# A change to a kernel

A Trainium2 kernel in raw Bass. Each change is traced through the code before it is run; then its result is given, and at the end why.

## The inputs

The reference program's inputs, by name, type and shape:

~~~text
x: float32 [16, 256, 256]
ctx_1024: float32 [16, 256, 256]
mask_BxSxS2_fk0: float32 [16, 256, 256]
L0_xattn_Wq: float32 [256, 256]
L0_xattn_bq: float32 [256]
L0_xattn_Wk: float32 [256, 256]
L0_xattn_bk: float32 [256]
L0_xattn_Wv: float32 [256, 256]
L0_xattn_bv: float32 [256]
L0_xattn_Wo: float32 [256, 256]
L0_xattn_bo: float32 [256]
L0_xattn_Wg: float32 [256, 256]
L0_xattn_bg: float32 [256]
L0_xattn_W1: float32 [1024, 256]
L0_xattn_b1: float32 [1024]
L0_xattn_W2: float32 [256, 1024]
L0_xattn_b2: float32 [256]
L0_xattn_g1: float32 [256]
L0_xattn_be1: float32 [256]
L0_xattn_g2: float32 [256]
L0_xattn_be2: float32 [256]
L1_xattn_ln1_s: float32 [256]
L1_xattn_ln1_b: float32 [256]
L1_xattn_sa_wq: float32 [256, 256]
L1_xattn_sa_wk: float32 [256, 256]
L1_xattn_sa_wv: float32 [256, 256]
L1_xattn_sa_wo: float32 [256, 256]
L1_xattn_ln2_s: float32 [256]
L1_xattn_ln2_b: float32 [256]
L1_xattn_ca_wq: float32 [256, 256]
L1_xattn_ca_wk: float32 [256, 256]
L1_xattn_ca_wv: float32 [256, 256]
L1_xattn_ca_wo: float32 [256, 256]
L1_xattn_ln3_s: float32 [256]
L1_xattn_ln3_b: float32 [256]
L1_xattn_mlp_w1: float32 [256, 1024]
L1_xattn_mlp_b1: float32 [1024]
L1_xattn_mlp_w2: float32 [1024, 256]
L1_xattn_mlp_b2: float32 [256]
~~~

## The kernel

This version passes the check below. Parts that the changes do not touch are left out, as marked.

~~~python
from contextlib import ExitStack
import concourse.bass as bass
from concourse import mybir
F32 = mybir.dt.float32
F32R = mybir.dt.float32r
BF16 = mybir.dt.bfloat16
ALU = mybir.AluOpType
ACT = mybir.ActivationFunctionType
AX_X = mybir.AxisListType.X
P = 128
B, S, D = 16, 256, 256
H, HD = 16, 16
FF = 1024
KC = D // P
TT = S // P
FT = FF // P
CH = 4
BLK = 32
NPASS = 3
MLP = (0, 2)
KEYED = (1, 2)
ALL = (0, 1, 2)
NTASK = NPASS * B
Q_PARTS = (0, 0, 1, 1, 0, 2)
K_PARTS = (0, 1, 0, 1, 2, 0)
NBLK = len(Q_PARTS)
ROWS = NBLK * HD
NSPLIT = 3
TOP = CH * NSPLIT
VW = HD + 1
HEAD = tuple(8 * (c // 2) + 2 * j + c % 2 for c in range(CH) for j in range(CH))
LN_EPS = (1e-5, 1e-6, 1e-6)
MASKED = 1e9
HUGE = 3e38
WQ, WK, WV, WO, WG = range(5)
C_LN, C_LN2, C_BQ, C_BK, C_B1, NCOL = 0, 12, 20, 22, 24, 40
R_BV, R_BO, R_BG, R_B2, NROW = 0, 1, 2, 3, 5
UNITS = (("a", 0, (WQ, WK, WV)), ("a", 0, (WO, WG)), ("w1", 0, ()), ("w2", 0, ()),
         ("a", 1, (WQ, WK, WV)), ("a", 1, (WO,)), ("w1", 1, ()), ("w2", 1, ()),
         ("a", 2, (WQ, WK, WV)), ("a", 2, (WO,)))
LAG = 3
T_LAG, E_LAG = 6, 7
PV_LAG = (8, 11, 11)
V_AT = 10
UNIT_AT = {(-2, 14): (0,), (-1, 13): (1,), (0, 3): (2,), (0, 12): (3,),
           (14, 12): (4,), (16, 13): (5,), (17, 9): (6,), (17, 14): (7,), (30, 12): (8,), (32, 13): (9,)}
UNIT_LOAD_AT = {(-2, 2): 0, (-1, 0): 1, (-1, 14): 2, (0, 5): 3, (1, 0): 4, (15, 0): 5, (17, 1): 6, (17, 11): 7,
                (18 - 1, 15): 8, (31, 0): 9}
UNIT_QKV, UNIT_O = {0: 0, 1: 4, 2: 8}, {0: 1, 1: 5, 2: 9}
GATE_AT, W2_AT = 12, (11, 12, 14)
O_AT = (13, 14, 13)
UNIT_W1, UNIT_W2 = {0: 2, 2: 6}, {0: 3, 2: 7}
class Task:
    def __init__(self, p, c, i=None):
        self.p, self.c, self.i, self.par = p, c, i, c % 2
        self.b = c if i is None else i * 2 + c
        self.first = i is None and c == 0
class Step:
    def __init__(self, s=None, p=0, j=0, i=None):
        self.s = s
        def at(off):
            if i is not None:
                return Task(p, 2 + j + off, i)
            return Task((s + off) // B, (s + off) % B) if 0 <= s + off < NTASK else None
        self.nxt2, self.nxt, self.cur = at(2), at(1), at(0)
        self.prev, self.old, self.older = at(-1), at(-2), at(-3)
def steps(eng, body):
    for s in range(-2, 2):
        body(Step(s))
    for p in range(NPASS):
        with eng.Fori(0, (B - 4) // 2) as i:
            for j in range(2):
                body(Step(p=p, j=j, i=i))
        for s in range(B * p + B - 2, B * p + B + 2):
            body(Step(s))
class Event:
    def __init__(self, sem, per=1, passes=ALL, credit=0):
        self.sem, self.per, self.passes, self.credit = sem, per, passes, credit
    def after(self, task, k=None):
        before = B * sum(q < task.p for q in self.passes)
        if task.p not in self.passes:
            return before * self.per + self.credit
        k = self.per if k is None else k
        const = (before + task.c) * self.per + k + self.credit
        return const if task.i is None else task.i * (2 * self.per) + const
class DmaEvent:
    def __init__(self, sems, dmas=1, passes=ALL, credit=0):
        self.sems, self.dmas, self.passes, self.credit = sems, dmas, passes, credit
    def of(self, task):
        return self.sems[task.par]
    def after(self, task):
        before = B * sum(q < task.p for q in self.passes)
        const = 16 * (self.dmas * ((before + task.c) // 2 + 1) + self.credit)
        return const if task.i is None else task.i * (16 * self.dmas) + const
def two_layers(nc, x, ctx, mask, wa, wm1, wm2, cols, rows, ident, out):
    with ExitStack() as es:
        def sb(name, shape, dt=F32):
            return es.enter_context(nc.sbuf_tensor(name, shape, dt))
        def sem(name):
            return es.enter_context(nc.semaphore(name))
        def ev(name, per=1, passes=ALL, credit=0):
            return Event(sem(name), per, passes, credit)
        def dev(name, dmas=1, passes=ALL, credit=0):
            return DmaEvent([sem(f"{name}_{i}") for i in range(2)], dmas, passes, credit)
# ... lines 105 to 109 left out
        cols_sb = sb("cols_sb", [P, NCOL])
# ... lines 111 to 116 left out
        tf_a, tf_b = sb("tf_a", [P, KC, S]), sb("tf_b", [P, KC, S])
        xt_hi, xt_lo = sb("xt_hi", [P, KC, S], F32R), sb("xt_lo", [P, KC, S], F32R)
        c_in = sb("c_in", [P, TT, D])
        ct_hl = sb("ct_hl", [P, 2, KC, S], F32R)
        ct_hi, ct_lo = ct_hl[:, 0], ct_hl[:, 1]
        q_f, k_f = sb("q_f", [P, KC, S]), sb("k_f", [P, KC, S])
        q_part, k_part = sb("q_part", [P, 3, KC, S], BF16), sb("k_part", [P, 3, KC, S], BF16)
# ... lines 124 to 127 left out
        top = sb("top", [P, 2, TT, CH])
        top_part = sb("top_part", [P, 2, TT, CH, NSPLIT], BF16)
        top_rest = sb("top_rest", [P, TT, CH])
        zeros = sb("zeros", [P, TT, CH])
# ... lines 132 to 143 left out
        x2t_hi, x2t_lo = sb("x2t_hi", [P, KC, S], F32R), sb("x2t_lo", [P, KC, S], F32R)
# ... lines 145 to 149 left out
        s_ps = es.enter_context(nc.psum_tensor("s_ps", [P, 2, 512], F32))
        t_ps = es.enter_context(nc.psum_tensor("t_ps", [P, 2, 512], F32))
        o_ps = es.enter_context(nc.psum_tensor("o_ps", [P, 512], F32))
        m_ps = es.enter_context(nc.psum_tensor("m_ps", [P, 512], F32))
        d_ps = es.enter_context(nc.psum_tensor("d_ps", [P, 2, 512], F32))
        x_mid = nc.dram_tensor("x_mid", (2, B, S, D), F32, kind="Internal").ap()
        ct_kept = nc.dram_tensor("ct_kept", (B, P, 2, KC, S), F32, kind="Internal").ap()
        parts = nc.dram_tensor("parts", (2, 2, 3, KC, HD, H // KC, S), BF16, kind="Internal").ap()
        def tokens(dram):
            return dram.rearrange("(t p) d -> p t d", p=P)
        passed = sem("passed")
# ... lines 161 to 163 left out
        ct_stored, ct_landed = dev("ct_stored", 1, (0,)), dev("ct_landed", 1, (2,))
        q_written, k_written = dev("q_written", KC), dev("k_written", KC)
        stacked, stored = dev("stacked", 2 * NBLK), dev("stored", credit=1)
        xt_mm, ct_mm, x2t_mm = ev("xt_mm"), ev("ct_mm", 1, (0,)), ev("x2t_mm", 1, MLP)
        q_mm, k_mm, v_mm = ev("q_mm"), ev("k_mm"), ev("v_mm")
        s_mm, t_mm, pv_mm = ev("s_mm", H), ev("t_mm", H, (0,)), ev("pv_mm", CH)
        top_mm, st_mm = ev("top_mm", CH, KEYED), ev("st_mm", H, KEYED)
        proj_mm = ev("proj_mm")
        w1_mm, w2_mm = ev("w1_mm", 4, MLP), ev("w2_mm", 1, MLP)
        xt_f, ct_f, x2t_f = ev("xt_f"), ev("ct_f", 1, (0,)), ev("x2t_f", 1, MLP)
        q_done, k_done = ev("q_done"), ev("k_done")
# ... lines 175 to 177 left out
        setup, chosen, zeroed = sem("setup"), sem("chosen"), sem("zeroed")
        causal_made, unit_hi, unit_lo = sem("causal_made"), sem("unit_hi"), sem("unit_lo")
        ln_stats, ln_mv, ln_ve, x_hat = ev("ln_stats"), ev("ln_mv"), ev("ln_ve"), ev("x_hat")
        ln2_stats, ln2_mv = ev("ln2_stats", 1, MLP), ev("ln2_mv", 1, MLP)
        ln2_ve, x2_hat_done = ev("ln2_ve", 1, MLP), ev("x2_hat_done", 1, MLP)
        xt_h, ct_h, x2t_h, ot_h = ev("xt_h"), ev("ct_h", 1, (0,)), ev("x2t_h", 1, MLP), ev("ot_h")
        q_p1, q_p2, k_p1, k_p2 = ev("q_p1"), ev("q_p2"), ev("k_p1"), ev("k_p2")
        v_done, u_done, pt_odd = ev("v_done"), ev("u_done", H), ev("pt_odd", H // 2, (0,))
        top_1, top_r, top_2, top_3 = (ev(f"top_{n}", CH, KEYED) for n in ("1", "r", "2", "3"))
        bias_done, rden_done, o_norm = ev("bias_done", 1, (0,)), ev("rden_done"), ev("o_norm")
# ... lines 188 to 193 left out
        def has(task, passes=ALL):
            return task is not None and task.p in passes
        def earlier_head(st, h, back):
            return (st.cur, h - back) if h >= back else (st.prev, h - back + H)
        def head_at(st, h, lag, passes):
            t, ht = earlier_head(st, h, lag)
            return (t, ht) if has(t, passes) else (None, 0)
        def chunk_at(st, h, back=0):
            for t, n in ((st.cur, h), (st.prev, h + H)):
                n -= (PV_LAG[t.p] if t else 0) + back
                if t and n % CH == 0 and 0 <= n < H:
                    return t, n // CH
            return None, 0
        def ring_free(eng, st, t, ht):
            back = (t, ht - 8) if ht >= 8 else (st.prev if t is st.cur else st.old, ht + 8)
            if back[0] and ht % CH < 2:
                eng.wait_ge(pv_mm.sem, pv_mm.after(back[0], back[1] // CH + 1))
# ... lines 211 to 239 left out
            def source(task):
                return x[task.b] if task.p == 0 else x_mid[task.p - 1, task.b]
# ... lines 242 to 333 left out
        def _(pe):
# ... lines 335 to 337 left out
            def product(dst, pairs, opens=True, closes=True):
                terms = [t for lh, ll, rh, rl in pairs for t in ((lh, rh), (lh, rl), (ll, rh))]
                for n, (lhs, rhs) in enumerate(terms):
                    last = mm(dst, lhs, rhs, start=(opens and n == 0), stop=(closes and n == len(terms) - 1))
                return last
            def flip(dst, src):
                for k in range(KC):
                    for t in range(TT):
                        last = nc.tensor.transpose(dst[:, k * S + t * P:k * S + (t + 1) * P],
                                                   src[:, t, k * P:(k + 1) * P], ident_sb[:, :])
                return last
            def features(bank, w, src_hi, src_lo):
                for m in range(KC):
                    c = slice(m * P, (m + 1) * P)
                    last = product(d_ps[:, bank, m * S:(m + 1) * S],
                                   [(w_hi[:, w, k, c], w_lo[:, w, k, c], src_hi[:, k, :], src_lo[:, k, :])
                                    for k in range(KC)])
                return last
            def bank_1_free(st):
                if st.nxt:
                    pe.wait_ge(v_done.sem, v_done.after(st.nxt))
                elif has(st.old, MLP):
                    pe.wait_ge(h_done.sem, h_done.after(st.old))
                else:
                    pe.wait_ge(x2_done.sem, x2_done.after(st.old))
            def by_token(bank, sources, opens=True, closes=True):
                for t in range(TT):
                    c = slice(t * P, (t + 1) * P)
                    last = product(d_ps[:, bank, t * D:(t + 1) * D],
                                   [(a_hi[:, k, c], a_lo[:, k, c], w_hi[:, w, k, :], w_lo[:, w, k, :])
                                    for a_hi, a_lo, w in sources for k in range(KC)],
                                   opens and t == 0, closes and t == TT - 1)
                return last
            def weights(task, units):
                if task.first:
                    pe.wait_ge(unit_hi, units[task.p] + 1)
                    pe.wait_ge(unit_lo, units[task.p] + 1)
# ... lines 375 to 386 left out
            def transposed_probs(t, h, st):
                pe.wait_ge(p_done.sem, p_done.after(t, h + 1))
                before, hb = (t, h - 2) if h >= 2 else (st.prev if t is st.cur else st.old, h + H - 2)
                if before and h % 2:
                    pe.wait_ge(pt_odd.sem, pt_odd.after(before, hb // 2 + 1))
                elif before:
                    pe.wait_ge(pt_even.sem, pt_even.after(before, hb // 2 + 1))
                for k in range(TT):
                    for q in range(TT):
                        c = k * S + q * P
                        last = nc.tensor.transpose(t_ps[:, h % 2, c:c + P],
                                                   prob[:, h % 4, q, k * P:(k + 1) * P], ident_sb[:, :])
                last.then_inc(t_mm.sem, 1)
            def top_rows(st, t, c):
                pe.wait_ge(top_3.sem, top_3.after(t, c + 1))
                before = st.prev if t is st.cur else st.old
                if c >= 2:
                    pe.wait_ge(o_done.sem, o_done.after(t, c - 1))
                else:
                    pe.wait_ge(o_done.sem, o_done.after(before, c + 3 if before.p else CH))
                for q in range(TT):
                    last = mm(o_ps[ROWS:ROWS + TOP, S + q * P:S + (q + 1) * P],
                              top_part[:, c % 2, q].rearrange("p j n -> p (j n)"), ident_bf[:, :],
                              start=True, stop=True, tile_position=(0, ROWS))
                last.then_inc(top_mm.sem, 1)
# ... lines 412 to 459 left out
            def slot(st, h):
                if has(st.cur):
                    scores(st, h)
                t, ht = head_at(st, h, LAG, (0,))
                if t:
                    transposed_probs(t, ht, st)
                t, ht = head_at(st, h, CH + 1, KEYED)
                if t and ht % CH == 0:
                    top_rows(st, t, ht // CH)
                if h == 1 and has(st.old, MLP):
# ... lines 470 to 474 left out
                    flip(m_ps, x2_hat).then_inc(x2t_mm.sem, 1)
                if h == 2 and has(st.nxt):
                    weights(st.nxt, UNIT_QKV)
                    pe.wait_ge(xt_h.sem, xt_h.after(st.nxt))
                    pe.wait_ge(xt_l.sem, xt_l.after(st.nxt))
                    if st.old:
                        pe.wait_ge(x2_done.sem, x2_done.after(st.old))
# ... lines 482 to 500 left out
                if 5 <= h <= 8 and has(st.old, MLP):
                    n = h - 5
                    if n == 0:
                        weights(st.old, UNIT_W1)
                        pe.wait_ge(x2t_h.sem, x2t_h.after(st.old))
                        pe.wait_ge(x2t_l.sem, x2t_l.after(st.old))
                        if st.nxt:
                            pe.wait_ge(k_done.sem, k_done.after(st.nxt))
# ... lines 509 to 528 left out
                    by_token(1, [(*kv, WV)]).then_inc(v_mm.sem, 1)
                if h == GATE_AT and has(st.prev, (0,)):
                    weights(st.prev, UNIT_O)
                    pe.wait_ge(ct_h.sem, ct_h.after(st.prev))
                    pe.wait_ge(ct_l.sem, ct_l.after(st.prev))
                    bank_1_free(st)
                    by_token(1, [(ct_hi, ct_lo, WG)], closes=False)
# ... lines 536 to 576 left out
        def _(act):
# ... lines 578 to 585 left out
            def probs(st, h):
                t = st.cur
                act.wait_ge(u_done.sem, u_done.after(t, h + 1))
                for q in range(TT):
                    last = nc.scalar.activation(prob[:, h % 4, q, :], prob[:, h % 4, q, :], ACT.Exp,
                                                bias=neg_max[:, h % 4, q:q + 1], scale=-1.0)
                last.then_inc(p_done.sem, 1)
            def keyed_probs(st, t, h):
                act.wait_ge(st_mm.sem, st_mm.after(t, h + 1))
                ring_free(act, st, t, h)
                n = 384 if t.p == 1 else 512
                nc.scalar.activation(prob_t[:, h % 8, 0:n], t_ps[:, h % 2, 0:n], ACT.Exp, scale=-1.0)\
                    .then_inc(e_done.sem, 1)
            def top_copies(t, c):
                act.wait_ge(top_mm.sem, top_mm.after(t, c + 1))
                first = HEAD[CH * c]
                rows = q_stack[ROWS:ROWS + TOP, t.par, first:first + 2 * CH - 1:2, :]
                nc.scalar.activation(rows, o_ps[ROWS:ROWS + TOP, S:2 * S].unsqueeze(1).to_broadcast([TOP, CH, S]),
                                     ACT.Copy).then_inc(top_row.sem, 1)
            def affine(dst, col_g, col_b, done):
                for k in range(KC):
                    last = nc.scalar.activation(dst[:, k, :], m_ps[:, k * S:(k + 1) * S], ACT.Identity,
                                                bias=cols_sb[:, col_b + k:col_b + k + 1],
                                                scale=cols_sb[:, col_g + k:col_g + k + 1])
                last.then_inc(done.sem, 1)
            def slot(st, h):
                t, ht = head_at(st, h, E_LAG, KEYED)
                if t:
                    keyed_probs(st, t, ht)
                t, ht = head_at(st, h, CH + 1, KEYED)
                if t and ht % CH == 0:
                    top_copies(t, ht // CH)
                if h == 2 and has(st.old, MLP):
                    act.wait_ge(x2t_mm.sem, x2t_mm.after(st.old))
                    if has(st.old, (0,)):
                        act.wait_ge(ct_h.sem, ct_h.after(st.old))
                        act.wait_ge(ct_l.sem, ct_l.after(st.old))
                    else:
                        act.wait_ge(x2t_l.sem, x2t_l.after(st.older if has(st.older, MLP) else Task(0, B - 1)))
                    c = C_LN2 + 4 * MLP.index(st.old.p)
                    affine(tf_b, c, c + 2, x2t_f)
                if h == 3 and has(st.nxt):
                    act.wait_ge(q_mm.sem, q_mm.after(st.nxt))
                    if st.cur:
                        act.wait_ge(q_p3.sem, q_p3.after(st.cur))
                    if st.nxt.p == 0:
                        for m in range(KC):
                            last = nc.scalar.activation(q_f[:, m, :], d_ps[:, 1, m * S:(m + 1) * S], ACT.Identity,
                                                        bias=cols_sb[:, C_BQ + m:C_BQ + m + 1], scale=-0.25)
                    else:
                        last = nc.scalar.activation(q_f[:, :, :], d_ps[:, 1, :].rearrange("p (m s) -> p m s", m=KC),
                                                    ACT.Copy, scale=-0.25)
                    last.then_inc(q_done.sem, 1)
                if h == 4 and has(st.nxt):
                    act.wait_ge(k_mm.sem, k_mm.after(st.nxt))
                    if st.cur:
                        act.wait_ge(k_p3.sem, k_p3.after(st.cur))
                    if st.nxt.p == 0:
                        for m in range(KC):
                            last = nc.scalar.activation(k_f[:, m, :], d_ps[:, 0, m * S:(m + 1) * S], ACT.Identity,
                                                        bias=cols_sb[:, C_BK + m:C_BK + m + 1])
                    else:
                        last = nc.scalar.activation(k_f[:, :, :], d_ps[:, 0, :].rearrange("p (m s) -> p m s", m=KC),
                                                    ACT.Copy)
                    last.then_inc(k_done.sem, 1)
                if h == 5 and has(st.prev, (0,)):
                    act.wait_ge(ct_mm.sem, ct_mm.after(st.prev))
                    if st.old:
                        act.wait_ge(x2t_h.sem, x2t_h.after(st.old))
                        act.wait_ge(x2t_l.sem, x2t_l.after(st.old))
                        act.wait_ge(ct_l.sem, ct_l.after(st.old))
                    nc.scalar.activation(tf_b[:, :, :], m_ps[:, :].rearrange("p (k s) -> p k s", k=KC), ACT.Copy)\
                        .then_inc(ct_f.sem, 1)
                if 6 <= h <= 9 and has(st.old, MLP):
                    n = h - 6
                    act.wait_ge(w1_mm.sem, w1_mm.after(st.old, n + 1))
# ... lines 662 to 669 left out
                if h == 14 and has(st.nxt2):
                    act.wait_ge(xt_mm.sem, xt_mm.after(st.nxt2))
                    if st.nxt:
                        act.wait_ge(xt_l.sem, xt_l.after(st.nxt))
                    c = C_LN + 4 * st.nxt2.p
                    affine(tf_a, c, c + 2, xt_f)
                t, ht = head_at(st, h, LAG, (0,))
                if t and ht % 2 == 0:
                    act.wait_ge(t_mm.sem, t_mm.after(t, ht + 1))
# ... lines 679 to 684 left out
        def _(dve):
# ... lines 686 to 691 left out
            v.tensor_copy(ident_bf[:, :], ident_sb[:, :]).then_inc(setup, 1)
            v.tensor_reduce(one_hot[ROWS:ROWS + TOP, :], ident_sb[ROWS:ROWS + TOP, ROWS:ROWS + TOP]
                            .rearrange("p (j n) -> p j n", n=NSPLIT), AX_X, ALU.add).then_inc(setup, 1)
            v.memset(zeros[:, :, :], 0.0).then_inc(zeroed, 1)
            dve.wait_ge(zeroed, 1)
            def score_guard(st, h):
                t = st.cur
                dve.wait_ge(s_mm.sem, s_mm.after(t, h + 1))
                if t.p == 2:
                    v.tensor_reduce(top[:, h // CH % 2, :, h % CH], s_ps[:, h % 2, :].rearrange("p (q k) -> p q k", q=TT),
                                    AX_X, ALU.min).then_inc(u_done.sem, 1)
                    return
                before, hb = earlier_head(st, h, 4)
                if has(before, (0,)):
                    dve.wait_ge(t_mm.sem, t_mm.after(before, hb + 1))
                if h == 0 and t.p == 0:
                    dve.wait_ge(bias_done.sem, bias_done.after(t))
                if h == 0 and t.first and t.p == 1:
                    dve.wait_ge(causal_made, 3)
                dve.sem_inc(passed, 1)
                for q in range(TT):
                    n = (q + 1) * P if t.p == 1 else S
                    bias = causal[:, q, 0:n] if t.p == 1 else bias_sb[:, t.par, q, 0:n]
                    least = top[:, h // CH % 2, q, h % CH:h % CH + 1] if t.p == 1 else neg_max[:, h % 4, q:q + 1]
                    last = v.tensor_tensor_reduce(prob[:, h % 4, q, 0:n], s_ps[:, h % 2, q * S:q * S + n], bias,
                                                  1.0, HUGE, ALU.add, ALU.min, least)
                last.then_inc(u_done.sem, 1)
            def top_split(st, t, c):
                dve.wait_ge(u_done.sem, u_done.after(t, CH * (c + 1)))
                before, cb = (t, c - 2) if c >= 2 else (st.prev if t is st.cur else st.old, c + 2)
                if has(before, KEYED):
                    dve.wait_ge(top_mm.sem, top_mm.after(before, cb + 1))
                src, part = top[:, c % 2], top_part[:, c % 2]
                v.tensor_tensor(part[:, :, :, 0], src, zeros[:, :, :], ALU.add).then_inc(top_1.sem, 1)
                dve.wait_ge(top_1.sem, top_1.after(t, c + 1))
                v.tensor_tensor(top_rest[:, :, :], src, part[:, :, :, 0], ALU.subtract).then_inc(top_r.sem, 1)
                dve.wait_ge(top_r.sem, top_r.after(t, c + 1))
                v.tensor_tensor(part[:, :, :, 1], top_rest[:, :, :], zeros[:, :, :], ALU.add).then_inc(top_2.sem, 1)
                dve.wait_ge(top_2.sem, top_2.after(t, c + 1))
                v.tensor_tensor(part[:, :, :, 2], top_rest[:, :, :], part[:, :, :, 1], ALU.subtract)\
                    .then_inc(top_3.sem, 1)
            def statistics(src, st_t, done):
                for t in range(TT):
                    last = v.bn_stats(st_t[:, t, :], src[:, t, :])
                last.then_inc(done.sem, 1)
# ... lines 737 to 744 left out
            def normalise(dst, src, mv_t, rstd_t, done):
                for t in range(TT):
                    last = v.tensor_scalar(dst[:, t, :], src[:, t, :], mv_t[:, t, 0:1], rstd_t[:, t:t + 1],
                                           ALU.subtract, ALU.mult)
                last.then_inc(done.sem, 1)
            def slot(st, h):
                t, ht = head_at(st, h, CH, KEYED)
                if t and ht % CH == 0:
                    top_split(st, t, ht // CH)
                if h == 9 and has(st.prev):
                    dve.wait_ge(o_done.sem, o_done.after(st.prev))
                    v.reciprocal(rden[:, :, :], o_q[:, :, :, HD]).then_inc(rden_done.sem, 1)
                    dve.wait_ge(rden_done.sem, rden_done.after(st.prev))
# ... lines 758 to 769 left out
                    if c == 0 and last:
                        dve.wait_ge(o_norm.sem, o_norm.after(last))
                    v.transpose(o_q[:, c].rearrange("p b w -> p (b w)"), o_ps[:, 0:S]).then_inc(o_done.sem, 1)
                if h == 10 and has(st.prev):
                    dve.wait_ge(o_norm.sem, o_norm.after(st.prev))
                    if st.old:
                        dve.wait_ge(ot_l.sem, ot_l.after(st.old))
                    v.transpose(o_f[:, :, :].rearrange("p k s -> p (k s)"),
                                o_n[:, :].rearrange("p k b w -> p (k b w)")).then_inc(ot_f.sem, 1)
                if h == 3 and has(st.old, MLP):
                    dve.wait_ge(x2t_f.sem, x2t_f.after(st.old))
                    v.tensor_copy(x2t_hi[:, :, :], tf_b[:, :, :]).then_inc(x2t_h.sem, 1)
                if h == 3 and has(st.nxt, (0,)):
                    dve.wait_ge(mask_landed.of(st.nxt), mask_landed.after(st.nxt))
                    v.tensor_scalar(bias_sb[:, st.nxt.par], bias_sb[:, st.nxt.par], 1.0, -MASKED,
                                    ALU.subtract, ALU.mult).then_inc(bias_done.sem, 1)
                if h == 4 and has(st.nxt):
                    dve.wait_ge(q_done.sem, q_done.after(st.nxt))
                    if st.cur:
                        dve.wait_ge(q_written.of(st.cur), q_written.after(st.cur))
                    v.tensor_copy(q_part[:, 0], q_f[:, :, :]).then_inc(q_p1.sem, 1)
                if h == 5 and has(st.nxt):
                    dve.wait_ge(k_done.sem, k_done.after(st.nxt))
                    if st.cur:
                        dve.wait_ge(k_written.of(st.cur), k_written.after(st.cur))
                    v.tensor_copy(k_part[:, 0], k_f[:, :, :]).then_inc(k_p1.sem, 1)
                    dve.wait_ge(q_r.sem, q_r.after(st.nxt))
                    v.tensor_copy(q_part[:, 1], q_f[:, :, :]).then_inc(q_p2.sem, 1)
                if h == 6 and has(st.nxt):
                    dve.wait_ge(k_r.sem, k_r.after(st.nxt))
                    v.tensor_copy(k_part[:, 1], k_f[:, :, :]).then_inc(k_p2.sem, 1)
                if h == 6 and has(st.prev, (0,)):
                    dve.wait_ge(ct_f.sem, ct_f.after(st.prev))
                    if st.old:
                        dve.wait_ge(proj_mm.sem, proj_mm.after(st.old))
                        dve.wait_ge(ct_stored.of(st.old), ct_stored.after(st.old))
                    v.tensor_copy(ct_hi[:, :, :], tf_b[:, :, :]).then_inc(ct_h.sem, 1)
                if 7 <= h <= 10 and has(st.old, MLP):
                    n = h - 7
                    dve.wait_ge(h_done.sem, h_done.after(st.old, n + 1))
                    v.tensor_copy(h_hi[:, 2 * n:2 * n + 2, :], h_f[:, n % 2]).then_inc(h_h.sem, 1)
                if h == 10 and has(st.prev):
                    dve.wait_ge(ot_f.sem, ot_f.after(st.prev))
                    if st.old:
                        dve.wait_ge(proj_mm.sem, proj_mm.after(st.old))
# ... lines 815 to 878 left out
                    dve.wait_ge(t_mm.sem, t_mm.after(t, ht + 1))
                    ring_free(dve, st, t, ht)
                    v.tensor_copy(prob_t[:, ht % 8], t_ps[:, 1, :]).then_inc(pt_odd.sem, 1)
                if h == 15 and has(st.nxt2):
                    dve.wait_ge(xt_f.sem, xt_f.after(st.nxt2))
                    if st.nxt:
                        dve.wait_ge(v_mm.sem, v_mm.after(st.nxt))
                    v.tensor_copy(xt_hi[:, :, :], tf_a[:, :, :]).then_inc(xt_h.sem, 1)
                if st.s is not None:
                    for u in UNIT_AT.get((st.s, h), ()):
                        dve.wait_ge(unit_landed, 16 * (u + 1))
# ... lines 890 to 895 left out
        def _(pool):
# ... lines 897 to 903 left out
            pool.wait_ge(causal_made, 4)
            g.affine_select(out=later[:, :], in_=later[:, :], compare_op=ALU.is_ge, fill=MASKED, base=0,
                            pattern=[[1, P]], channel_multiplier=-1).then_inc(causal_made, 1)
            pool.wait_ge(const_landed, 48)
            g.tensor_tensor(rows_sb[:, R_BO, :], rows_sb[:, R_BO, :], rows_sb[:, R_BG, :], ALU.add)\
                .then_inc(causal_made, 1)
            pool.wait_ge(causal_made, 6)
            def sub(dst, a, b, done):
                if b.dtype == F32R:
                    b = b.bitcast(F32)
                g.tensor_tensor(dst, a, b, ALU.subtract).then_inc(done, 1)
            def per_token(row):
                return rows_sb[:, row, :].unsqueeze(1).to_broadcast([P, TT, D])
            def slot(st, h):
                if h == 15 and has(st.nxt2):
                    pool.wait_ge(xt_h.sem, xt_h.after(st.nxt2))
                    sub(xt_lo[:, :, :], tf_a[:, :, :], xt_hi[:, :, :], xt_l.sem)
                if h == 3 and has(st.old, MLP):
                    pool.wait_ge(x2t_h.sem, x2t_h.after(st.old))
                    sub(x2t_lo[:, :, :], tf_b[:, :, :], x2t_hi[:, :, :], x2t_l.sem)
                if h == 4 and has(st.nxt):
                    pool.wait_ge(q_p1.sem, q_p1.after(st.nxt))
                    sub(q_f[:, :, :], q_f[:, :, :], q_part[:, 0], q_r.sem)
                if h == 5 and has(st.nxt):
                    pool.wait_ge(k_p1.sem, k_p1.after(st.nxt))
                    sub(k_f[:, :, :], k_f[:, :, :], k_part[:, 0], k_r.sem)
                    pool.wait_ge(q_p2.sem, q_p2.after(st.nxt))
                    sub(q_part[:, 2], q_f[:, :, :], q_part[:, 1], q_p3.sem)
                if h == 6 and has(st.nxt):
                    pool.wait_ge(k_p2.sem, k_p2.after(st.nxt))
                    sub(k_part[:, 2], k_f[:, :, :], k_part[:, 1], k_p3.sem)
                if h == 6 and has(st.prev, (0,)):
                    pool.wait_ge(ct_h.sem, ct_h.after(st.prev))
                    sub(ct_lo[:, :, :], tf_b[:, :, :], ct_hi[:, :, :], ct_l.sem)
                if 7 <= h <= 10 and has(st.old, MLP):
                    n = h - 7
                    pool.wait_ge(h_h.sem, h_h.after(st.old, n + 1))
                    sub(h_lo[:, 2 * n:2 * n + 2, :], h_f[:, n % 2], h_hi[:, 2 * n:2 * n + 2, :], h_l.sem)
                if h == 10 and has(st.prev, (0,)):
                    pool.wait_ge(res_landed.of(st.prev), res_landed.after(st.prev))
                    g.tensor_tensor(x_res[:, :, :], x_res[:, :, :], per_token(R_BO), ALU.add).then_inc(res_done.sem, 1)
                if h == 10 and has(st.prev):
                    pool.wait_ge(ot_h.sem, ot_h.after(st.prev))
                    sub(ot_lo[:, :, :], o_f[:, :, :], ot_hi[:, :, :], ot_l.sem)
                if h == 12 and has(st.old, MLP):
                    pool.wait_ge(x2_hat_done.sem, x2_hat_done.after(st.old))
                    r = R_B2 + MLP.index(st.old.p)
                    g.tensor_tensor(x2[:, st.old.par], x2[:, st.old.par], per_token(r), ALU.add)\
                        .then_inc(x2b_done.sem, 1)
                if h == 10 and has(st.nxt2):
                    pool.wait_ge(ln_ve.sem, ln_ve.after(st.nxt2))
                    if st.nxt:
                        pool.wait_ge(x_hat.sem, x_hat.after(st.nxt))
                    g.tensor_tensor(rstd[:, :], ve[:, :], minus_half[:, :], ALU.pow).then_inc(ln_rstd.sem, 1)
                if h == 14 and has(st.prev, MLP):
                    pool.wait_ge(ln2_ve.sem, ln2_ve.after(st.prev))
                    g.tensor_tensor(rstd2[:, :], ve2[:, :], minus_half[:, :], ALU.pow).then_inc(ln2_rstd.sem, 1)
                if st.s is not None:
                    for u in UNIT_AT.get((st.s, h), ()):
                        pool.wait_ge(unit_hi, u + 1)
                        _, place, hi, lo = unit_io(u)
                        sub(lo, place, hi, unit_lo)
            steps(pool, lambda st: [slot(st, h) for h in range(H)])
def kernel(**inputs):
# ... lines 968 to 990 left out
    args = [nc.dram_tensor(k, v.shape, mybir.dt.from_np(v.dtype), kind="ExternalInput").ap() for k, v in arrays.items()]
    out = nc.dram_tensor("out", (B, S, D), F32, kind="ExternalOutput").ap()
# ... lines 993 to 996 left out
~~~

## The check

Each version is built for the chip and then run in the instruction-level simulator with its race detector on. The run must end, and the outputs must be finite and agree with the reference within bounds. A version can fail by a data race, a semaphore race, a deadlock, NaN or inf, wrong values, a read of memory that it has not written, or a refusal by the build. The simulator fills memory that was never written with NaN and refuses most reads of bytes that still belong to an earlier tile. The race detector takes semaphore waits and drains, with what follows from them, as order. Queue order serves between TensorE's matmuls and transposes, except in the row-tile case below; on another engine it does not order a compute instruction's write after an earlier compute instruction's read, whatever the distance. It also counts as data races, when nothing orders them, two engines on one PSUM bank and 32-partition quadrant, reads included; two matmuls from different row tiles of one tiling mode into one bank and quadrant; and two Pool instructions in which different Q7 cores both read or both write the same 16 partitions, the cores being counted from each operand's start partition. A wait on an engine's compute instruction covers its earlier compute instructions. Most reads of SBUF or PSUM bytes last written under another tensor's name are refused, padding included.

## Change 1, to the kernel above

~~~diff
--- before.py
+++ after.py
@@ -39,9 +39,10 @@
          ("a", 1, (WQ, WK, WV)), ("a", 1, (WO,)), ("w1", 1, ()), ("w2", 1, ()),
          ("a", 2, (WQ, WK, WV)), ("a", 2, (WO,)))
 LAG = 3
-T_LAG, E_LAG = 6, 7
-PV_LAG = (8, 11, 11)
+R_LAG, T_LAG, E_LAG = 6, 7, 8
+PV_LAG = (8, 12, 12)
 V_AT = 10
+NORM_AT = (6, 10, 10)
 UNIT_AT = {(-2, 14): (0,), (-1, 13): (1,), (0, 3): (2,), (0, 12): (3,),
            (14, 12): (4,), (16, 13): (5,), (17, 9): (6,), (17, 14): (7,), (30, 12): (8,), (32, 13): (9,)}
 UNIT_LOAD_AT = {(-2, 2): 0, (-1, 0): 1, (-1, 14): 2, (0, 5): 3, (1, 0): 4, (15, 0): 5, (17, 1): 6, (17, 11): 7,
@@ -180,8 +181,8 @@
         ln_stats, ln_mv, ln_ve, x_hat = ev("ln_stats"), ev("ln_mv"), ev("ln_ve"), ev("x_hat")
         ln2_stats, ln2_mv = ev("ln2_stats", 1, MLP), ev("ln2_mv", 1, MLP)
         ln2_ve, x2_hat_done = ev("ln2_ve", 1, MLP), ev("x2_hat_done", 1, MLP)
-        xt_h, ct_h, x2t_h, ot_h = ev("xt_h"), ev("ct_h", 1, (0,)), ev("x2t_h", 1, MLP), ev("ot_h")
-        q_p1, q_p2, k_p1, k_p2 = ev("q_p1"), ev("q_p2"), ev("k_p1"), ev("k_p2")
+        ot_h = ev("ot_h")
+        q_p2, k_p2 = ev("q_p2"), ev("k_p2")
         v_done, u_done, pt_odd = ev("v_done"), ev("u_done", H), ev("pt_odd", H // 2, (0,))
         top_1, top_r, top_2, top_3 = (ev(f"top_{n}", CH, KEYED) for n in ("1", "r", "2", "3"))
         bias_done, rden_done, o_norm = ev("bias_done", 1, (0,)), ev("rden_done"), ev("o_norm")
@@ -463,7 +464,7 @@
                 t, ht = head_at(st, h, LAG, (0,))
                 if t:
                     transposed_probs(t, ht, st)
-                t, ht = head_at(st, h, CH + 1, KEYED)
+                t, ht = head_at(st, h, R_LAG, KEYED)
                 if t and ht % CH == 0:
                     top_rows(st, t, ht // CH)
                 if h == 1 and has(st.old, MLP):
@@ -475,7 +476,7 @@
                     flip(m_ps, x2_hat).then_inc(x2t_mm.sem, 1)
                 if h == 2 and has(st.nxt):
                     weights(st.nxt, UNIT_QKV)
-                    pe.wait_ge(xt_h.sem, xt_h.after(st.nxt))
+                    pe.wait_ge(xt_f.sem, xt_f.after(st.nxt))
                     pe.wait_ge(xt_l.sem, xt_l.after(st.nxt))
                     if st.old:
                         pe.wait_ge(x2_done.sem, x2_done.after(st.old))
@@ -502,7 +503,7 @@
                     n = h - 5
                     if n == 0:
                         weights(st.old, UNIT_W1)
-                        pe.wait_ge(x2t_h.sem, x2t_h.after(st.old))
+                        pe.wait_ge(x2t_f.sem, x2t_f.after(st.old))
                         pe.wait_ge(x2t_l.sem, x2t_l.after(st.old))
                         if st.nxt:
                             pe.wait_ge(k_done.sem, k_done.after(st.nxt))
@@ -529,7 +530,7 @@
                     by_token(1, [(*kv, WV)]).then_inc(v_mm.sem, 1)
                 if h == GATE_AT and has(st.prev, (0,)):
                     weights(st.prev, UNIT_O)
-                    pe.wait_ge(ct_h.sem, ct_h.after(st.prev))
+                    pe.wait_ge(ct_f.sem, ct_f.after(st.prev))
                     pe.wait_ge(ct_l.sem, ct_l.after(st.prev))
                     bank_1_free(st)
                     by_token(1, [(ct_hi, ct_lo, WG)], closes=False)
@@ -602,60 +603,69 @@
                 rows = q_stack[ROWS:ROWS + TOP, t.par, first:first + 2 * CH - 1:2, :]
                 nc.scalar.activation(rows, o_ps[ROWS:ROWS + TOP, S:2 * S].unsqueeze(1).to_broadcast([TOP, CH, S]),
                                      ACT.Copy).then_inc(top_row.sem, 1)
-            def affine(dst, col_g, col_b, done):
-                for k in range(KC):
-                    last = nc.scalar.activation(dst[:, k, :], m_ps[:, k * S:(k + 1) * S], ACT.Identity,
-                                                bias=cols_sb[:, col_b + k:col_b + k + 1],
-                                                scale=cols_sb[:, col_g + k:col_g + k + 1])
+            def affine(high, dst, col_g, col_b, done):
+                for out_t in (high, dst):
+                    for k in range(KC):
+                        last = nc.scalar.activation(out_t[:, k, :], m_ps[:, k * S:(k + 1) * S], ACT.Identity,
+                                                    bias=cols_sb[:, col_b + k:col_b + k + 1],
+                                                    scale=cols_sb[:, col_g + k:col_g + k + 1])
                 last.then_inc(done.sem, 1)
             def slot(st, h):
                 t, ht = head_at(st, h, E_LAG, KEYED)
                 if t:
                     keyed_probs(st, t, ht)
-                t, ht = head_at(st, h, CH + 1, KEYED)
+                t, ht = head_at(st, h, R_LAG, KEYED)
                 if t and ht % CH == 0:
                     top_copies(t, ht // CH)
                 if h == 2 and has(st.old, MLP):
                     act.wait_ge(x2t_mm.sem, x2t_mm.after(st.old))
                     if has(st.old, (0,)):
-                        act.wait_ge(ct_h.sem, ct_h.after(st.old))
                         act.wait_ge(ct_l.sem, ct_l.after(st.old))
                     else:
                         act.wait_ge(x2t_l.sem, x2t_l.after(st.older if has(st.older, MLP) else Task(0, B - 1)))
                     c = C_LN2 + 4 * MLP.index(st.old.p)
-                    affine(tf_b, c, c + 2, x2t_f)
+                    affine(x2t_hi, tf_b, c, c + 2, x2t_f)
                 if h == 3 and has(st.nxt):
                     act.wait_ge(q_mm.sem, q_mm.after(st.nxt))
                     if st.cur:
                         act.wait_ge(q_p3.sem, q_p3.after(st.cur))
-                    if st.nxt.p == 0:
-                        for m in range(KC):
-                            last = nc.scalar.activation(q_f[:, m, :], d_ps[:, 1, m * S:(m + 1) * S], ACT.Identity,
-                                                        bias=cols_sb[:, C_BQ + m:C_BQ + m + 1], scale=-0.25)
-                    else:
-                        last = nc.scalar.activation(q_f[:, :, :], d_ps[:, 1, :].rearrange("p (m s) -> p m s", m=KC),
-                                                    ACT.Copy, scale=-0.25)
+                        act.wait_ge(q_written.of(st.cur), q_written.after(st.cur))
+                    act.sem_inc(passed, 1)
+                    for dst in (q_part[:, 0], q_f[:, :, :]):
+                        if st.nxt.p == 0:
+                            for m in range(KC):
+                                last = nc.scalar.activation(dst[:, m, :], d_ps[:, 1, m * S:(m + 1) * S], ACT.Identity,
+                                                            bias=cols_sb[:, C_BQ + m:C_BQ + m + 1], scale=-0.25)
+                        else:
+                            last = nc.scalar.activation(dst, d_ps[:, 1, :].rearrange("p (m s) -> p m s", m=KC),
+                                                        ACT.Copy, scale=-0.25)
                     last.then_inc(q_done.sem, 1)
                 if h == 4 and has(st.nxt):
                     act.wait_ge(k_mm.sem, k_mm.after(st.nxt))
                     if st.cur:
                         act.wait_ge(k_p3.sem, k_p3.after(st.cur))
-                    if st.nxt.p == 0:
-                        for m in range(KC):
-                            last = nc.scalar.activation(k_f[:, m, :], d_ps[:, 0, m * S:(m + 1) * S], ACT.Identity,
-                                                        bias=cols_sb[:, C_BK + m:C_BK + m + 1])
-                    else:
-                        last = nc.scalar.activation(k_f[:, :, :], d_ps[:, 0, :].rearrange("p (m s) -> p m s", m=KC),
-                                                    ACT.Copy)
+                        act.wait_ge(k_written.of(st.cur), k_written.after(st.cur))
+                    act.sem_inc(passed, 1)
+                    for dst in (k_part[:, 0], k_f[:, :, :]):
+                        if st.nxt.p == 0:
+                            for m in range(KC):
+                                last = nc.scalar.activation(dst[:, m, :], d_ps[:, 0, m * S:(m + 1) * S], ACT.Identity,
+                                                            bias=cols_sb[:, C_BK + m:C_BK + m + 1])
+                        else:
+                            last = nc.scalar.activation(dst, d_ps[:, 0, :].rearrange("p (m s) -> p m s", m=KC),
+                                                        ACT.Copy)
                     last.then_inc(k_done.sem, 1)
                 if h == 5 and has(st.prev, (0,)):
                     act.wait_ge(ct_mm.sem, ct_mm.after(st.prev))
                     if st.old:
-                        act.wait_ge(x2t_h.sem, x2t_h.after(st.old))
                         act.wait_ge(x2t_l.sem, x2t_l.after(st.old))
                         act.wait_ge(ct_l.sem, ct_l.after(st.old))
-                    nc.scalar.activation(tf_b[:, :, :], m_ps[:, :].rearrange("p (k s) -> p k s", k=KC), ACT.Copy)\
-                        .then_inc(ct_f.sem, 1)
+                        act.wait_ge(proj_mm.sem, proj_mm.after(st.old))
+                        act.wait_ge(ct_stored.of(st.old), ct_stored.after(st.old))
+                    turned = m_ps[:, :].rearrange("p (k s) -> p k s", k=KC)
+                    act.sem_inc(passed, 1)
+                    nc.scalar.activation(ct_hi[:, :, :], turned, ACT.Copy)
+                    nc.scalar.activation(tf_b[:, :, :], turned, ACT.Copy).then_inc(ct_f.sem, 1)
                 if 6 <= h <= 9 and has(st.old, MLP):
                     n = h - 6
                     act.wait_ge(w1_mm.sem, w1_mm.after(st.old, n + 1))
@@ -671,8 +681,9 @@
                     act.wait_ge(xt_mm.sem, xt_mm.after(st.nxt2))
                     if st.nxt:
                         act.wait_ge(xt_l.sem, xt_l.after(st.nxt))
+                        act.wait_ge(v_mm.sem, v_mm.after(st.nxt))
                     c = C_LN + 4 * st.nxt2.p
-                    affine(tf_a, c, c + 2, xt_f)
+                    affine(xt_hi, tf_a, c, c + 2, xt_f)
                 t, ht = head_at(st, h, LAG, (0,))
                 if t and ht % 2 == 0:
                     act.wait_ge(t_mm.sem, t_mm.after(t, ht + 1))
@@ -692,8 +703,6 @@
             v.tensor_copy(ident_bf[:, :], ident_sb[:, :]).then_inc(setup, 1)
             v.tensor_reduce(one_hot[ROWS:ROWS + TOP, :], ident_sb[ROWS:ROWS + TOP, ROWS:ROWS + TOP]
                             .rearrange("p (j n) -> p j n", n=NSPLIT), AX_X, ALU.add).then_inc(setup, 1)
-            v.memset(zeros[:, :, :], 0.0).then_inc(zeroed, 1)
-            dve.wait_ge(zeroed, 1)
             def score_guard(st, h):
                 t = st.cur
                 dve.wait_ge(s_mm.sem, s_mm.after(t, h + 1))
@@ -716,20 +725,6 @@
                     last = v.tensor_tensor_reduce(prob[:, h % 4, q, 0:n], s_ps[:, h % 2, q * S:q * S + n], bias,
                                                   1.0, HUGE, ALU.add, ALU.min, least)
                 last.then_inc(u_done.sem, 1)
-            def top_split(st, t, c):
-                dve.wait_ge(u_done.sem, u_done.after(t, CH * (c + 1)))
-                before, cb = (t, c - 2) if c >= 2 else (st.prev if t is st.cur else st.old, c + 2)
-                if has(before, KEYED):
-                    dve.wait_ge(top_mm.sem, top_mm.after(before, cb + 1))
-                src, part = top[:, c % 2], top_part[:, c % 2]
-                v.tensor_tensor(part[:, :, :, 0], src, zeros[:, :, :], ALU.add).then_inc(top_1.sem, 1)
-                dve.wait_ge(top_1.sem, top_1.after(t, c + 1))
-                v.tensor_tensor(top_rest[:, :, :], src, part[:, :, :, 0], ALU.subtract).then_inc(top_r.sem, 1)
-                dve.wait_ge(top_r.sem, top_r.after(t, c + 1))
-                v.tensor_tensor(part[:, :, :, 1], top_rest[:, :, :], zeros[:, :, :], ALU.add).then_inc(top_2.sem, 1)
-                dve.wait_ge(top_2.sem, top_2.after(t, c + 1))
-                v.tensor_tensor(part[:, :, :, 2], top_rest[:, :, :], part[:, :, :, 1], ALU.subtract)\
-                    .then_inc(top_3.sem, 1)
             def statistics(src, st_t, done):
                 for t in range(TT):
                     last = v.bn_stats(st_t[:, t, :], src[:, t, :])
@@ -748,10 +743,7 @@
                                            ALU.subtract, ALU.mult)
                 last.then_inc(done.sem, 1)
             def slot(st, h):
-                t, ht = head_at(st, h, CH, KEYED)
-                if t and ht % CH == 0:
-                    top_split(st, t, ht // CH)
-                if h == 9 and has(st.prev):
+                if has(st.prev) and h == NORM_AT[st.prev.p]:
                     dve.wait_ge(o_done.sem, o_done.after(st.prev))
                     v.reciprocal(rden[:, :, :], o_q[:, :, :, HD]).then_inc(rden_done.sem, 1)
                     dve.wait_ge(rden_done.sem, rden_done.after(st.prev))
@@ -770,45 +762,27 @@
                     if c == 0 and last:
                         dve.wait_ge(o_norm.sem, o_norm.after(last))
                     v.transpose(o_q[:, c].rearrange("p b w -> p (b w)"), o_ps[:, 0:S]).then_inc(o_done.sem, 1)
-                if h == 10 and has(st.prev):
+                if has(st.prev) and h == NORM_AT[st.prev.p] + 1:
                     dve.wait_ge(o_norm.sem, o_norm.after(st.prev))
                     if st.old:
                         dve.wait_ge(ot_l.sem, ot_l.after(st.old))
                     v.transpose(o_f[:, :, :].rearrange("p k s -> p (k s)"),
                                 o_n[:, :].rearrange("p k b w -> p (k b w)")).then_inc(ot_f.sem, 1)
-                if h == 3 and has(st.old, MLP):
-                    dve.wait_ge(x2t_f.sem, x2t_f.after(st.old))
-                    v.tensor_copy(x2t_hi[:, :, :], tf_b[:, :, :]).then_inc(x2t_h.sem, 1)
                 if h == 3 and has(st.nxt, (0,)):
                     dve.wait_ge(mask_landed.of(st.nxt), mask_landed.after(st.nxt))
                     v.tensor_scalar(bias_sb[:, st.nxt.par], bias_sb[:, st.nxt.par], 1.0, -MASKED,
                                     ALU.subtract, ALU.mult).then_inc(bias_done.sem, 1)
-                if h == 4 and has(st.nxt):
-                    dve.wait_ge(q_done.sem, q_done.after(st.nxt))
-                    if st.cur:
-                        dve.wait_ge(q_written.of(st.cur), q_written.after(st.cur))
-                    v.tensor_copy(q_part[:, 0], q_f[:, :, :]).then_inc(q_p1.sem, 1)
                 if h == 5 and has(st.nxt):
-                    dve.wait_ge(k_done.sem, k_done.after(st.nxt))
-                    if st.cur:
-                        dve.wait_ge(k_written.of(st.cur), k_written.after(st.cur))
-                    v.tensor_copy(k_part[:, 0], k_f[:, :, :]).then_inc(k_p1.sem, 1)
                     dve.wait_ge(q_r.sem, q_r.after(st.nxt))
                     v.tensor_copy(q_part[:, 1], q_f[:, :, :]).then_inc(q_p2.sem, 1)
                 if h == 6 and has(st.nxt):
                     dve.wait_ge(k_r.sem, k_r.after(st.nxt))
                     v.tensor_copy(k_part[:, 1], k_f[:, :, :]).then_inc(k_p2.sem, 1)
-                if h == 6 and has(st.prev, (0,)):
-                    dve.wait_ge(ct_f.sem, ct_f.after(st.prev))
-                    if st.old:
-                        dve.wait_ge(proj_mm.sem, proj_mm.after(st.old))
-                        dve.wait_ge(ct_stored.of(st.old), ct_stored.after(st.old))
-                    v.tensor_copy(ct_hi[:, :, :], tf_b[:, :, :]).then_inc(ct_h.sem, 1)
                 if 7 <= h <= 10 and has(st.old, MLP):
                     n = h - 7
                     dve.wait_ge(h_done.sem, h_done.after(st.old, n + 1))
                     v.tensor_copy(h_hi[:, 2 * n:2 * n + 2, :], h_f[:, n % 2]).then_inc(h_h.sem, 1)
-                if h == 10 and has(st.prev):
+                if has(st.prev) and h == NORM_AT[st.prev.p] + 1:
                     dve.wait_ge(ot_f.sem, ot_f.after(st.prev))
                     if st.old:
                         dve.wait_ge(proj_mm.sem, proj_mm.after(st.old))
@@ -879,11 +853,6 @@
                     dve.wait_ge(t_mm.sem, t_mm.after(t, ht + 1))
                     ring_free(dve, st, t, ht)
                     v.tensor_copy(prob_t[:, ht % 8], t_ps[:, 1, :]).then_inc(pt_odd.sem, 1)
-                if h == 15 and has(st.nxt2):
-                    dve.wait_ge(xt_f.sem, xt_f.after(st.nxt2))
-                    if st.nxt:
-                        dve.wait_ge(v_mm.sem, v_mm.after(st.nxt))
-                    v.tensor_copy(xt_hi[:, :, :], tf_a[:, :, :]).then_inc(xt_h.sem, 1)
                 if st.s is not None:
                     for u in UNIT_AT.get((st.s, h), ()):
                         dve.wait_ge(unit_landed, 16 * (u + 1))
@@ -904,6 +873,8 @@
             pool.wait_ge(causal_made, 4)
             g.affine_select(out=later[:, :], in_=later[:, :], compare_op=ALU.is_ge, fill=MASKED, base=0,
                             pattern=[[1, P]], channel_multiplier=-1).then_inc(causal_made, 1)
+            g.memset(zeros[:, :, :], 0.0).then_inc(zeroed, 1)
+            pool.wait_ge(zeroed, 1)
             pool.wait_ge(const_landed, 48)
             g.tensor_tensor(rows_sb[:, R_BO, :], rows_sb[:, R_BO, :], rows_sb[:, R_BG, :], ALU.add)\
                 .then_inc(causal_made, 1)
@@ -914,18 +885,35 @@
                 g.tensor_tensor(dst, a, b, ALU.subtract).then_inc(done, 1)
             def per_token(row):
                 return rows_sb[:, row, :].unsqueeze(1).to_broadcast([P, TT, D])
+            def top_split(st, t, c):
+                pool.wait_ge(u_done.sem, u_done.after(t, CH * (c + 1)))
+                before, cb = (t, c - 2) if c >= 2 else (st.prev if t is st.cur else st.old, c + 2)
+                if has(before, KEYED):
+                    pool.wait_ge(top_mm.sem, top_mm.after(before, cb + 1))
+                src, part = top[:, c % 2], top_part[:, c % 2]
+                g.tensor_tensor(part[:, :, :, 0], src, zeros[:, :, :], ALU.add).then_inc(top_1.sem, 1)
+                pool.wait_ge(top_1.sem, top_1.after(t, c + 1))
+                g.tensor_tensor(top_rest[:, :, :], src, part[:, :, :, 0], ALU.subtract).then_inc(top_r.sem, 1)
+                pool.wait_ge(top_r.sem, top_r.after(t, c + 1))
+                g.tensor_tensor(part[:, :, :, 1], top_rest[:, :, :], zeros[:, :, :], ALU.add).then_inc(top_2.sem, 1)
+                pool.wait_ge(top_2.sem, top_2.after(t, c + 1))
+                g.tensor_tensor(part[:, :, :, 2], top_rest[:, :, :], part[:, :, :, 1], ALU.subtract)\
+                    .then_inc(top_3.sem, 1)
             def slot(st, h):
+                t, ht = head_at(st, h, CH, KEYED)
+                if t and ht % CH == 0:
+                    top_split(st, t, ht // CH)
                 if h == 15 and has(st.nxt2):
-                    pool.wait_ge(xt_h.sem, xt_h.after(st.nxt2))
+                    pool.wait_ge(xt_f.sem, xt_f.after(st.nxt2))
                     sub(xt_lo[:, :, :], tf_a[:, :, :], xt_hi[:, :, :], xt_l.sem)
                 if h == 3 and has(st.old, MLP):
-                    pool.wait_ge(x2t_h.sem, x2t_h.after(st.old))
+                    pool.wait_ge(x2t_f.sem, x2t_f.after(st.old))
                     sub(x2t_lo[:, :, :], tf_b[:, :, :], x2t_hi[:, :, :], x2t_l.sem)
                 if h == 4 and has(st.nxt):
-                    pool.wait_ge(q_p1.sem, q_p1.after(st.nxt))
+                    pool.wait_ge(q_done.sem, q_done.after(st.nxt))
                     sub(q_f[:, :, :], q_f[:, :, :], q_part[:, 0], q_r.sem)
                 if h == 5 and has(st.nxt):
-                    pool.wait_ge(k_p1.sem, k_p1.after(st.nxt))
+                    pool.wait_ge(k_done.sem, k_done.after(st.nxt))
                     sub(k_f[:, :, :], k_f[:, :, :], k_part[:, 0], k_r.sem)
                     pool.wait_ge(q_p2.sem, q_p2.after(st.nxt))
                     sub(q_part[:, 2], q_f[:, :, :], q_part[:, 1], q_p3.sem)
@@ -933,7 +921,7 @@
                     pool.wait_ge(k_p2.sem, k_p2.after(st.nxt))
                     sub(k_part[:, 2], k_f[:, :, :], k_part[:, 1], k_p3.sem)
                 if h == 6 and has(st.prev, (0,)):
-                    pool.wait_ge(ct_h.sem, ct_h.after(st.prev))
+                    pool.wait_ge(ct_f.sem, ct_f.after(st.prev))
                     sub(ct_lo[:, :, :], tf_b[:, :, :], ct_hi[:, :, :], ct_l.sem)
                 if 7 <= h <= 10 and has(st.old, MLP):
                     n = h - 7
@@ -942,7 +930,7 @@
                 if h == 10 and has(st.prev, (0,)):
                     pool.wait_ge(res_landed.of(st.prev), res_landed.after(st.prev))
                     g.tensor_tensor(x_res[:, :, :], x_res[:, :, :], per_token(R_BO), ALU.add).then_inc(res_done.sem, 1)
-                if h == 10 and has(st.prev):
+                if has(st.prev) and h == NORM_AT[st.prev.p] + 1:
                     pool.wait_ge(ot_h.sem, ot_h.after(st.prev))
                     sub(ot_lo[:, :, :], o_f[:, :, :], ot_hi[:, :, :], ot_l.sem)
                 if h == 12 and has(st.old, MLP):
~~~

### Trace

**Step 1. The diff in order.**
- Constants: R_LAG 6 is new, T_LAG 6→7, E_LAG 7→8, keyed PV_LAG 11→12, NORM_AT (6, 10, 10).
- Semaphores xt_h, ct_h, x2t_h, q_p1 and k_p1 go.
- PE: top_rows moves to lag 6. Three waits change from `*_h` to `*_f`.
- ACT: top_copies moves to lag 6. `affine` writes xt_hi or x2t_hi and then tf_a or tf_b. ACT also writes q_part[:,0], k_part[:,0] and ct_hi, with waits on q_written, k_written, proj_mm, ct_stored and v_mm, and `sem_inc(passed, 1)`.
- DVE: loses the zeros memset, top_split and the copies of high parts. Normalisation moves to NORM_AT.
- Pool: gains the zeros memset and top_split. Its waits change to `*_f`/`*_done`, and ot_lo moves to NORM_AT+1.

**Step 2. Do the keyed lags still nest?** For chunk c:
- the DVE finishes head 4c+3 in slot 4c+3;
- Pool splits in slot 4c+4;
- PE top_rows and ACT top_copies run in 4c+6;
- keyed scores start at 4c+7;
- exponentials run in 4c+8 to 4c+11, and pv in 4c+12.

The old top_rows, scores, exponentials and pv were at 4c+5, 4c+6, 4c+7 and 4c+11, so all of them move by one. The extra slot leaves Pool two slots before top_rows. keyed_scores is partly left out; its slot distances to printed neighbours are unchanged.

**Step 3. o_ps at quadrant 3.** top_rows writes partitions 96 to 107, and the DVE transposes `o_ps[:, 0:S]` in that bank. For c=2 top_rows is in slot 14 and waits `o_done.after(t, 1)`. Chunk 0 has pv in slot 12. The transpose must run one slot after pv: the old code normalised in slot 9, ahead of the transpose block within a slot, with the last pv in slot 7, so a lag of two would already have blocked. The transpose is therefore in slot 13, before 14. For c=0 the count is 3 of the previous task: pv in slot 4, transpose in 5, top_rows in 6. For task 16 the previous task is in pass 0, so CH=4 is needed, with pv in slot 4 and transpose in 5. All are met in time.

**Step 4. Can NORM_AT block the DVE on itself?** The block waits o_done for all four chunks and stands before the transpose in `slot`. Pass 0: head 12 + 8 − 16 gives pv in slot 4, transpose 5, normalisation 6. Keyed: pv 8, transpose 9, normalisation 10. The next task's chunk 0 waits o_norm in slot 9 (pass 0) or 13 (keyed). ot_h and ot_lo follow in slot 7 or 11, before O_AT 13 or 14. No self-wait arises.

**Step 5. `top` now crosses engines: can the DVE overwrite it before Pool reads it?** Chunk c reuses the half of chunk c−2. score_guard waits only `s_mm.after(t, h + 1)` here. PE took top_rows of c−2 in slot 4(c−2)+6 = 4c−2 and executed `pe.wait_ge(top_3.sem, ...)` there. scores for head 4c come in slot 4c, later in the PE queue, and s_mm follows. Across tasks, chunk 2 of the previous task is taken in its slot 14 before slot 0, and chunk 3 in slot 2 before slot 4. top_3 follows both Pool reads of `src`, so the write is ordered. Pool's read follows `u_done`, count 4(c+1).

**Step 6. Pool's own hazards in top_split.** part[..., 0] is written after the wait on top_mm two chunks back. top_rest of chunk c was read by the third and fourth operations; chunk c+1 rewrites it only after `pool.wait_ge(top_1.sem, top_1.after(t, c + 1))`, and a wait on that instruction covers Pool's earlier ones. All operands start at partition 0, so core k stays on its own 16 partitions. Everything is SBUF; the Trainium skill bars Pool from PSUM only. zeros is memset on Pool and `pool.wait_ge(zeroed, 1)` stands before its first read.

**Step 7. Does Pool's blocking wait make a cycle?** In slot 8 Pool waits for head 7's u_done, a DVE slot 7 item. ACT slot 9 needs an h_l from Pool slot 8 at most, and PE slot 10 needs its top_3. In slot 4 Pool waits for head 3 and then q_done; DVE slot 5 needs q_r. DVE slot 6 needs k_r from Pool slot 5. Every arrow goes to an earlier or equal slot with a consistent order.

**Step 8. xt_hi and x2t_hi on ACT.** xt_hi in slot 14 waits xt_l(nxt) for Pool's read and `v_mm.after(st.nxt)` for PE's; v_mm was issued in slot 10. x2t_hi waits x2t_mm(old): that PE flip follows the older task's w1 matmuls in the queue. Pool's read by x2t_l(older) looks uncovered in the pass 0 branch, which waits only ct_l(old). ct_l(old) is issued by Pool in slot 6 of the step whose slot 3 issued x2t_l(older), so it covers it. Both reads of m_ps precede the `done` increment on the last activation.

**Step 9. q_part and k_part.** ACT waits q_p3(cur) and q_written(cur) before writing q_part[:,0]. The DVE dropped its q_written wait, yet writes q_part[:,1]: q_r comes from Pool after q_done, which follows ACT's waits. Pool's part 2 follows q_p2. The k side matches. The next same-parity DMA needs a later q_done, so its increment follows ACT's wait. Both activations apply the same scale and bias, so the residual remains against the same fp32 value.

**Step 10. ct_hi.** ACT waits ct_mm, x2t_l, ct_l, proj_mm and ct_stored for old; Pool's ct_lo inherits them through ct_f. proj_mm(old) is a slot 13 matter of the step before, and covers the gate's reads. Dropping ct_h is harmless, as the DVE no longer reads tf_b.

**Step 11. Waits the DVE lost elsewhere.** x_hat's overwrite could have leaned on xt_f, but q_r(nxt) in slot 5 still follows q_mm and so the flip. x2_hat could have leaned on x2t_f, but h_done(old) in slot 7 follows w1, after x2t_mm. The prologue's zeroed wait covered only DVE constants, and setup still increments after them.

**Step 12. ring and `passed`.** Head 8's exponential in slot 16 waits pv of chunk 0, slot 12. Heads 0 and 4 wait the previous task's pv in slots 4 and 8, ahead of 8 and 12. No printed line waits on `passed`. Left-out lines that might still name a removed semaphore cannot be judged.

**Step 13. Weighing.** No fault is found. The riskiest new access is Pool's read of `top` against the DVE's rewrite, closed by `pe.wait_ge(top_3.sem, top_3.after(t, c + 1))` ahead of the later s_mm. The residual risk lies in left-out lines. The forecast is that the version will pass.

Verdict before the run: it passes the check (chance of passing: 80 in 100).

### Result

The version passed the check. It also gave the right result on a Trainium2 chip.

## Why change 1 passed

A near version deadlocked:

~~~text
DeadlockException: Deadlock detected!
simulate(): machine quiescent with 15 timeline(s) still parked — deadlock:
  Core 0: DVE waits for an instruction of its own.
  The program has branches, so an instruction said to be still to come may never run.
  Core 0: DVE is stuck at I-9885 (StreamTranspose, kernel.py:763): o_norm (Sem173) is 0 and must be >= 1. DVE I-9899 (TensorTensor, kernel.py:752) would add 1, but comes 11 instructions after this wait, on the same engine; 17 more instructions would add to it.
  Core 0: PE is stuck at I-1574 (Matmult, kern
~~~

From that version to this one:

~~~diff
--- before.py
+++ after.py
@@ -43,4 +43,5 @@
 PV_LAG = (8, 12, 12)
 V_AT = 10
+NORM_AT = (6, 10, 10)
 UNIT_AT = {(-2, 14): (0,), (-1, 13): (1,), (0, 3): (2,), (0, 12): (3,),
            (14, 12): (4,), (16, 13): (5,), (17, 9): (6,), (17, 14): (7,), (30, 12): (8,), (32, 13): (9,)}
@@ -743,5 +744,5 @@
                 last.then_inc(done.sem, 1)
             def slot(st, h):
-                if h == 10 and has(st.prev):
+                if has(st.prev) and h == NORM_AT[st.prev.p]:
                     dve.wait_ge(o_done.sem, o_done.after(st.prev))
                     v.reciprocal(rden[:, :, :], o_q[:, :, :, HD]).then_inc(rden_done.sem, 1)
@@ -762,5 +763,5 @@
                         dve.wait_ge(o_norm.sem, o_norm.after(last))
                     v.transpose(o_q[:, c].rearrange("p b w -> p (b w)"), o_ps[:, 0:S]).then_inc(o_done.sem, 1)
-                if h == 10 and has(st.prev):
+                if has(st.prev) and h == NORM_AT[st.prev.p] + 1:
                     dve.wait_ge(o_norm.sem, o_norm.after(st.prev))
                     if st.old:
@@ -782,5 +783,5 @@
                     dve.wait_ge(h_done.sem, h_done.after(st.old, n + 1))
                     v.tensor_copy(h_hi[:, 2 * n:2 * n + 2, :], h_f[:, n % 2]).then_inc(h_h.sem, 1)
-                if h == 10 and has(st.prev):
+                if has(st.prev) and h == NORM_AT[st.prev.p] + 1:
                     dve.wait_ge(ot_f.sem, ot_f.after(st.prev))
                     if st.old:
@@ -930,5 +931,5 @@
                     pool.wait_ge(res_landed.of(st.prev), res_landed.after(st.prev))
                     g.tensor_tensor(x_res[:, :, :], x_res[:, :, :], per_token(R_BO), ALU.add).then_inc(res_done.sem, 1)
-                if h == 10 and has(st.prev):
+                if has(st.prev) and h == NORM_AT[st.prev.p] + 1:
                     pool.wait_ge(ot_h.sem, ot_h.after(st.prev))
                     sub(ot_lo[:, :, :], o_f[:, :, :], ot_hi[:, :, :], ot_l.sem)
~~~

The riskiest place is the moment when the DVE normalises a task. The DVE runs in program order. The normalisation block waits o_done for all four chunks of the previous task. It stands ahead of the transpose in `slot`, and chunk 0 of the next task waits `o_norm`. So the block must come after the last transpose of its own task, and no later than the next task's first.

With the transpose one slot after pv (that line is left out, so likely), pass 0 transposes chunk 3 in slot 12+8+1−16 = 5 and the next chunk 0 in slot 9. Its window is 6 to 9. In a keyed pass, with lag 12, the slots are 9 and 13, so the window is 10 to 13. At lag 11 it was 9 to 12, and slot 9 served both. Now no single slot does, and `h == NORM_AT[st.prev.p]` with (6, 10, 10) gives each pass its own.

The near version tested `h == 10` for every pass. In pass 0 the chunk 0 transpose of slot 9 waits for an `o_norm` that the same queue produces in slot 10. The message says this: the StreamTranspose is stuck with o_norm at 0, and the TensorTensor that would add 1 comes 11 instructions later on DVE. The rule comes from the code's order and the message.

The trace in hindsight. The forecast was right. Step 4 decided it: it recounts transpose 5, normalisation 6 and next chunk 0 at 9 for pass 0, and 9, 10 and 13 for keyed passes. Step 13 named the read of `top` as riskiest rather than this window.

A false phrase: step 5, "score_guard waits only `s_mm.after(t, h + 1)` here". That holds in pass 2; at task 16 it also waits t_mm for heads 0 to 3, and causal_made at head 0. Neither orders Pool's read, so the conclusion stands. Step 10 lists ct_mm among the waits for old, but the code has `ct_mm.after(st.prev)`; its conclusion stands too.

Steps 3 and 4 inferred the transpose slot. Steps 5, 7, 8, 9 and 11 also lean on left-out lines, such as scores, h_l and the DMA issue. The pass settles these doubts for the check, and the chip run gave the right result.

To carry over. When a pipeline lag grows for some passes only, recompute per pass the slot window between an in-order engine's last production for one task and its first reuse for the next. Check that any shared slot constant still lies in every window.
